# A change to a kernel

A Trainium2 kernel in Tile for eight cores. Each change is traced through the code before it is run; then its result is given, and at the end why.

## The inputs

From the reference program:

~~~python
kernel_name = 'mk_adj_resnorm_d1_adj_r2_2981d6'
_drawn_inputs = setup_float32
def setup_float32(seed: int=0):
    np.random.seed(seed)
    _w = jnp.asarray
    def _rec_inputs():
        import jax
        import jax.numpy as jnp
        _gk = jax.random.key(0)
        x = -0.000929 + 1 * jax.random.normal(jax.random.fold_in(_gk, 1), (8192, 64), jnp.float32)
        _w = (1.0 + jnp.arange(8192, dtype=jnp.float32)) ** (-0.5)
        _w = _w / _w.mean()
        _pij = jnp.clip(0.00195312 * _w[:, None] * _w[None, :], 0.0, 1.0)
        _a = jax.random.uniform(jax.random.fold_in(_gk, 2), (8192, 8192)) < _pij
        _a = jnp.logical_or(_a, jnp.eye(8192, dtype=bool))
        _af = _a.astype(jnp.float32)
        _af = _af * jax.random.uniform(jax.random.fold_in(_gk, 3), (8192, 8192), jnp.float32, 0.05, 1)
        adj = _af
        return (x, adj)
    x, adj = _rec_inputs()
    def _L0_gnn_setup():
        import jax, jax.numpy as jnp
        import numpy as np
        N = 8192
        F_IN = 64
        F_OUT = 64
        key = jax.random.key(0)
        k1, k2, k3 = jax.random.split(key, 3)
        inp = jax.random.normal(k1, (N, F_IN), dtype=jnp.float32)
        adj = jax.random.uniform(k2, (N, N), dtype=jnp.float32)
        limit = np.sqrt(6.0 / (F_IN + F_OUT)).astype(np.float32)
        W = jax.random.uniform(k3, (F_IN, F_OUT), dtype=jnp.float32, minval=-limit, maxval=limit)
        b = jnp.zeros((F_OUT,), dtype=jnp.float32)
        return {'input': inp, 'adj': adj, 'W': W, 'b': b}
    _L0_gnn_all = _L0_gnn_setup()
    _L0_gnn_in = {k: v for k, v in _L0_gnn_all.items() if k in ('W', 'b')}
    del _L0_gnn_all
    return {'x': x, 'adj': adj, 'L0_gnn_W': _L0_gnn_in['W'], 'L0_gnn_b': _L0_gnn_in['b']}
def setup_float32(seed=0):
    import zlib
    import numpy as np
    out = dict(_drawn_inputs(seed))
    spreads = {'L0_gnn_b': (0.0, 0.1)}
    factors = {}
    for name, (base, spread) in spreads.items():
        noise = np.random.default_rng([zlib.crc32(name.encode()), seed]).standard_normal(out[name].shape)
        drawn = base * np.exp(spread * noise) if base else spread * noise
        out[name] = jnp.asarray(drawn.astype(out[name].dtype))
    for name, factor in factors.items():
        out[name] = (out[name] * factor).astype(out[name].dtype)
    return out
def setup_inputs():
    return {k: jnp.asarray(v).astype(jnp.bfloat16) for k, v in setup_float32(0).items()}
~~~

## The kernel

This version passes the check below.

~~~python
import concourse.bass as bass
from concourse import mybir
from concourse.libnrt import PhysicalAddress, get_dma_mask_from_physical, logical_to_physical_core_id
from concourse.masks import make_identity
BF = mybir.dt.bfloat16
F32 = mybir.dt.float32
ALU = mybir.AluOpType
ACTF = mybir.ActivationFunctionType
F, R = 64, 8
ROWS = 1024
HALF = 4096
SEG = HALF // 4
P = 128
U = 256
NU = SEG // U
REGIONS = [(0, 4, 0), (512, 2, 4), (768, 1, 6), (896, 1, 7)]
PASSES = [
    (0, (0,), [1, 1, 1, 1]), (1, (0,), [1, 1, 1, 1]), (0, (1, 2, 3), [1, 1, 1, 1]), (1, (1,), [2, 2]), (1, (2,), [2, 2]),
    (1, (3,), [2, 1, 1])]
LAG = {1: (2, 3), 3: (2, 3), 4: (2, 3)}
def input_shard_spec():
    return {"adj": (("core_a", "core_b"), "hbm"), "x": ("hbm", None)}
def kernel(tc, ins, outs):
    nc = tc.nc
    x, adj, W, b = ins["x"], ins["adj"], ins["L0_gnn_W"], ins["L0_gnn_b"]
    out = outs[0]
    pid = nc.gpsimd.partition_id()
    spid = nc.sync.partition_id()
    ET = mybir.EngineType
    NPASS = len(PASSES)
    NTS = [sum(REGIONS[rg][1] for rg in p[1]) for p in PASSES]
    def base(eng, side):
        v = (spid if eng is nc.sync else pid) % 2
        return ROWS * v if side else ROWS - ROWS * v
    with (
        tc.sbuf_pool(name="const", bufs=1) as cp,
        tc.sbuf_pool(name="adjp", bufs=4) as ap_,
        tc.sbuf_pool(name="tsb", bufs=4) as tp,
        tc.sbuf_pool(name="zsb", bufs=2) as zp,
        tc.sbuf_pool(name="small", bufs=4) as sp,
        tc.psum_pool(name="acc", bufs=3) as accp,
        tc.psum_pool(name="fin", bufs=2) as finp,
        tc.psum_pool(name="ht", bufs=1) as htp,
        tc.psum_pool(name="hp", bufs=1) as hpp,
        tc.psum_pool(name="warm", bufs=1) as wp,
    ):
        xs = cp.tile([P, NU, 4, 2, F], BF, name="xs")
        for a in range(4):
            nc.scalar.dma_start(
                out=xs[32 * a:32 * a + 32].rearrange("q u b e f -> q u (b e f)"),
                in_=x[SEG * a:SEG * (a + 1), :].rearrange("(u q g) f -> q u (g f)", u=NU, q=32))
        ident = cp.tile([P, P], BF, name="ident")
        make_identity(nc, ident[:])
        sel = cp.tile([P, 2, R, 32], BF, name="sel")
        nc.gpsimd.memset(sel[:], 0.0)
        for side in range(2):
            for r in range(R):
                if r % 2 == r // 4:
                    a = r % 4 if side else r % 4 ^ 1
                    nc.gpsimd.tensor_copy(sel[:, side, r], ident[:, 32 * a:32 * a + 32])
        WIN = {4: (65, 65 + P), 2: (3, 3 + P), 1: (7, 7 + 2 * P)}
        wins = {}
        for T, (c, w) in WIN.items():
            wins[T] = cp.tile([P, 2, w], BF, name=f"win{T}")
            nc.gpsimd.memset(wins[T][:], 0.0)
            for side in range(2):
                st = 8 // T
                nc.gpsimd.tensor_copy(
                    wins[T][:, side, c:c + 31 * st + 1:st],
                    sel[:, side].rearrange("p r q -> p (r q)")[:, bass.ds(pid * 32, 32)])
        WWb = cp.tile([P, F], BF, name="WWb")
        nc.gpsimd.dma_start(out=WWb[0:F, :], in_=W[:, :])
        nc.gpsimd.dma_start(out=WWb[F:2 * F, :], in_=W[:, :])
        WD = cp.tile([P, P], BF, name="WD")
        nc.gpsimd.memset(WD[:], 0.0)
        for e in range(2):
            nc.gpsimd.dma_start(out=WD[F * e:F * e + F, F * e:F * e + F], in_=W[:, :])
        hs = cp.tile([P, NU, 4, 2, F], BF, name="hs")
        bz = cp.tile([P, 2, 4, F], BF, name="bz")
        nc.gpsimd.memset(bz[:], 0.0)
        for t in range(4):
            nc.gpsimd.dma_start(out=bz[0:1, 1, t], in_=b[:].rearrange("(o f) -> o f", o=1))
        ones = cp.tile([P, P], BF, name="ones")
        nc.gpsimd.memset(ones[:], 1.0)
        eps = cp.tile([P, 1], F32, name="eps")
        nc.gpsimd.memset(eps[:], 1e-5)
        root = cp.tile([P, 1], F32, name="root")
        nc.scalar.activation(root[:], eps[:], ACTF.Sqrt, bias=eps[:], scale=1.0)
        evs = [cp.tile([P, R, REGIONS[0][1], F], BF, name="ev0")[:]]
        obs = [evs[0][:, 0]]
        for i, (r0, T, _) in enumerate(REGIONS[1:]):
            evs.append(nc.dram_tensor(f"ev{i + 1}", [R, P * T, F], BF)[:, :, :])
            obs.append(cp.tile([P, T, F], BF, name=f"ob{i + 1}")[:])
        gate = cp.tile([P, 1], BF, name="gate")
        As = {}
        give = {g: cp.tile([P, NTS[g], F], BF, name=f"give{g}") for g in range(NPASS) if not PASSES[g][0]}
        take = {g: cp.tile([P, NTS[g], F], BF, name=f"take{g}") for g in give}
        GROUPS = [(0, (1, 4)), (0, (4, R))] + [(j, (1, R)) for j in range(1, len(REGIONS))]
        def slot(j, r):
            return evs[j][r, :, :] if j else evs[j][:, r]
        def mine(g, t):
            return obs[PASSES[g][1][0]][:, t, :]
        def tiles(g):
            first = REGIONS[PASSES[g][1][0]]
            return [(rg, REGIONS[rg][2] - first[2], REGIONS[rg][2], REGIONS[rg][1], REGIONS[rg][0] - first[0]) for rg in PASSES[g][1]]
        pieces = [(g, sum(p[2][:i]), n) for g, p in enumerate(PASSES) for i, n in enumerate(p[2])]
        accs, Ts, Zs, XT, fins, mvs = {}, {}, {}, {}, {}, {}
        def piece(g, u0, n):
            NT = NTS[g]
            RB = NT * 4
            if u0 == 0 and g < NPASS - 1:
                accs[g] = accp.tile([P, 512], F32, name="acc")
            A = ap_.tile([P, RB, n * U], BF, name="A")
            for a in range(4):
                c0 = SEG * a + u0 * U
                eng = nc.gpsimd if a == 3 and n * NT == 1 else nc.sync
                side, r0 = PASSES[g][0], REGIONS[PASSES[g][1][0]][0]
                eng.dma_start(
                    out=A[32 * a:32 * a + 32],
                    in_=adj[bass.ds(base(eng, side) + r0, P * NT), c0:c0 + n * U].rearrange("(rb r) c -> r rb c", r=32))
            As[g, u0] = A
            A32 = A[:].bitcast(F32).rearrange("p rb (k q b) -> p rb k b q", k=n, b=4)
            if g < NPASS - 1:
                T = tp.tile([P, RB, n, 4, 32], F32, name="T")
                nc.vector.transpose(T[:].rearrange("p rb k b r -> p (rb k) b r"), A32.rearrange("p rb k b q -> p (rb k) b q"))
            else:
                T = tp.tile([P, n, 4, RB, 32], F32, name="T")
                step = 2 if u0 + n == NU else 4
                if n > 1:
                    nc.vector.transpose(T[:].rearrange("p k b rb r -> p k rb b r"), A32.rearrange("p rb k b q -> p k rb b q"))
                else:
                    for b0 in range(0, 4, step):
                        b_ = slice(b0, b0 + step)
                        nc.vector.transpose(T[:, 0, b_].rearrange("p b rb r -> p rb b r"), A32[:, :, 0, b_])
            Ts[g, u0] = T
        def piece_pe(g, u0, n):
            NR = NTS[g] * P
            if g < NPASS - 1:
                acc = accs[g][:, 0:NR].rearrange("p (rb r) -> p rb r", r=32)
            if g < NPASS - 1:
                Tb = Ts[g, u0][:].bitcast(BF).rearrange("p rb k b (r e) -> p k b e rb r", e=2)
            else:
                Tb = Ts[g, u0][:].bitcast(BF).rearrange("p k b rb (r e) -> p k b e (rb r)", e=2)
            for k in range(n):
                for bb in range(4):
                    for e in range(2):
                        if g == NPASS - 1:
                            nc.tensor.matmul(
                                fins[g][:, 0], lhsT=Tb[:, k, bb, e], rhs=hs[:, u0 + k, bb, e, :],
                                start=False, stop=(u0 + k == NU - 1 and bb == 3 and e == 1))
                            continue
                        nc.tensor.matmul(
                            acc[64 * e:64 * e + 64], lhsT=xs[:, u0 + k, bb, e, :], rhs=Tb[:, k, bb, e],
                            start=(u0 + k == 0 and bb == 0), stop=(u0 + k == NU - 1 and bb == 3))
            if u0 + n == NU and g < NPASS - 1:
                Zs[g] = zp.tile([P, NR], BF, name="Z")
                nc.scalar.copy(Zs[g][:], accs[g][:, 0:NR])
        def h_flip(c):
            xt = htp.tile([P, 4, P], BF, name="xt")
            for i in range(4):
                nc.tensor.transpose(xt[:, i], xs[:, c, i].rearrange("p e f -> p (e f)"), ident[:])
            XT[c] = zp.tile([P, 4, P], BF, name="XT")
            nc.scalar.copy(XT[c][:], xt[:])
        def h_mul(c):
            hp = hpp.tile([P, 4, P], F32, name="hp")
            for i in range(4):
                nc.tensor.matmul(hp[:, i], lhsT=XT[c][:, i], rhs=WD[:], start=True, stop=True)
            nc.scalar.copy(hs[:, c].rearrange("p b e f -> p b (e f)"), hp[:])
        def residual(g):
            side = PASSES[g][0]
            for rg, t0, _, T, _ in tiles(g):
                r0 = REGIONS[rg][0]
                c = WIN[T][0]
                out = fins[g][:, t0:t0 + T].rearrange("p t f -> p (t f)")
                for u in range(r0 // U, (r0 + P * T - 1) // U + 1):
                    for i in range(8 // T):
                        st = c + (U * u - r0) // T * -1 - i
                        nc.tensor.matmul(
                            out, lhsT=wins[T][:, side, st:st + P],
                            rhs=xs[:, u].rearrange("p b e f -> p (b e f)")[:, T * i * F:T * (i + 1) * F], start=False, stop=False)
        def fin_pre(g):
            NT, side = NTS[g], PASSES[g][0]
            fins[g] = finp.tile([P, 4, F], F32, name="fin")
            out = fins[g][:, 0:NT].rearrange("p t f -> p (t f)")
            nc.tensor.matmul(out, lhsT=ones[:], rhs=bz[:, side, 0:NT].rearrange("p t f -> p (t f)"), start=True, stop=False)
            residual(g)
        def fin_take(g):
            NT, k = NTS[g], tiles(g)[0][2]
            t = next(t for t in take if PASSES[g][1][0] in PASSES[t][1])
            k -= tiles(t)[0][2]
            nc.tensor.matmul(
                fins[g][:, 0:NT].rearrange("p t f -> p (t f)"), lhsT=ident[:],
                rhs=take[t][:, k:k + NT].rearrange("p t f -> p (t f)"), start=False, stop=False)
        def fin_w(g):
            if PASSES[g][0]:
                fin_take(g)
            for _, t0, k, T, c0 in tiles(g):
                for t in range(T):
                    nc.tensor.matmul(
                        fins[g][:, t0 + t], lhsT=Zs[g][:, c0 + t:c0 + t + (P - 1) * T + 1:T], rhs=WWb[:], start=False, stop=t0 + t == NTS[g] - 1)
            if not PASSES[g][0]:
                nc.scalar.copy(give[g][:], fins[g][:, 0:NTS[g]])
        junk = wp.tile([P, 512], F32, name="junk")
        def keep_warm(k):
            for _ in range(k):
                nc.tensor.matmul(junk[:], lhsT=ident[:], rhs=hs[:, 0].rearrange("p b e f -> p (b e f)"), start=True, stop=True)
        def fin_stats(g):
            NT = NTS[g]
            mv = sp.tile([P, NT, 2], F32, name="mv")
            st = sp.tile([P, NT, 6], F32, name="st")
            sd = sp.tile([P, NT], F32, name="sd")
            mvs[g] = (mv, st, sd)
            for t in range(NT):
                nc.vector.bn_stats(st[:, t, :], fins[g][:, t])
        def fin_aggr(g):
            mv, st, sd = mvs[g]
            for t in range(NTS[g]):
                nc.vector.bn_aggr(mv[:, t, :], st[:, t, :])
            nc.scalar.activation(sd[:], mv[:, :, 1], ACTF.Sqrt, bias=eps[:], scale=1.0)
        def fin_recip(g):
            mv, st, sd = mvs[g]
            rs = sp.tile([P, NTS[g]], F32, name="rs")
            nc.vector.reciprocal(rs[:], sd[:])
            mvs[g] = (mv, rs)
        def fin_norm(g):
            NT = NTS[g]
            mv, rs = mvs[g]
            nm = sp.tile([P, NT], F32, name="nm")
            nc.vector.scalar_tensor_tensor(nm[:], mv[:, :, 0], -1.0, rs[:], ALU.mult, ALU.mult)
            for t in range(NT):
                nc.scalar.activation(mine(g, t), fins[g][:, t], ACTF.Identity, bias=nm[:, t:t + 1], scale=rs[:, t:t + 1])
        def fin_tail(g):
            mv, st, sd = mvs[g]
            xc = sp.tile([P, F], F32, name="xc")
            nc.vector.tensor_scalar(xc[:], fins[g][:, 0], mv[:, 0, 0:1], None, ALU.subtract)
            fin_recip(g)
            nc.vector.tensor_scalar(mine(g, 0), xc[:], mvs[g][1][:, 0:1], None, ALU.mult)
        def arms():
            for arm in tc.SwitchCoreId([ET.Pool]):
                first, rank = arm.logical - arm.logical % R, arm.logical % R
                phys = [logical_to_physical_core_id(first + r, arm.node_id_4, trn_type="TRN2") for r in range(R)]
                yield arm, rank, phys
        def send(cc, arm, phys, rank, to, dst, src, sem):
            at = PhysicalAddress.from_phys(phys[to], node_id=arm.node_id_4)
            assert at.rid == arm.pa.rid
            cc.remote_dma(dst, src, remote_sem=sem, pid=at.pnc, routing_id=at.rid,
                          dma_engine_mask=get_dma_mask_from_physical(phys[rank], phys[to]))
        def incs(phys, frm, to):
            return sum(bin(get_dma_mask_from_physical(phys[r], phys[to])).count("1") for r in frm)
        with tc.collective(replica_groups=[list(range(8))], shared_outs=evs + [t[:] for t in take.values()], sems=len(GROUPS) + len(take)) as cc:
            with tc.manual_schedule(engines={ET.DVE, ET.PE, ET.Activation, ET.SP}):
                last = {g: max(i for i, p in enumerate(pieces) if p[0] == g) for g in range(NPASS)}
                for i, (g, u0, n) in enumerate(pieces):
                    piece(g, u0, n)
                    for p in range(NPASS - 1):
                        if i == last[p] + 1:
                            fin_w(p)
                            if not PASSES[p][0]:
                                sem = cc.sems[len(GROUPS) + list(take).index(p)]
                                for arm, rank, phys in arms():
                                    send(cc, arm, phys, rank, rank ^ 1, take[p][:], give[p][:], sem)
                                    cc.wait_inc(sem, incs(phys, [rank ^ 1], rank), acquire=[take[p][:]])
                        if i == last[p]:
                            fin_pre(p)
                    if g == NPASS - 1 and u0 == 0:
                        fin_pre(g)
                    if g == NPASS - 1 and u0 + n == NU:
                        fin_take(g)
                    piece_pe(g, u0, n)
                    if g >= NPASS - 3 and u0 < NU // 2:
                        keep_warm(2)
                    if i < 2:
                        for c in (2 * i, 2 * i + 1):
                            h_flip(c)
                            h_mul(c)
                    for p in LAG:
                        if i == last[p] + LAG[p][0]:
                            fin_stats(p)
                            fin_aggr(p)
                        if i == last[p] + LAG[p][1]:
                            fin_recip(p)
                            fin_norm(p)
                fin_stats(NPASS - 1)
                fin_aggr(NPASS - 1)
                fin_tail(NPASS - 1)
            gp, gu, _ = pieces[-3]
            nc.gpsimd.tensor_copy(gate[:], As[gp, gu][:, 0, 0:1])
            for arm, rank, phys in arms():
                if rank == 0:
                    for sem, (j, (lo, hi)) in zip(cc.sems, GROUPS):
                        cc.wait_inc(sem, incs(phys, range(lo, hi), 0), acquire=[slot(j, slice(lo, hi))])
                else:
                    for sem, (j, (lo, hi)) in zip(cc.sems, GROUPS):
                        if lo <= rank < hi:
                            to = slot(j, rank)
                            to = to.rearrange("(p t) f -> p t f", p=P) if j else to
                            send(cc, arm, phys, rank, 0, to, obs[j], sem)
            ov = out[:, :].rearrange("(r n) f -> r n f", r=R)
            def rows(j):
                r0, T, _ = REGIONS[j]
                return ov[:, r0:r0 + P * T, :]
            for lo, hi in ((0, 4), (4, R)):
                nc.sync.dma_start(
                    out=rows(0)[lo:hi].rearrange("r (p t) f -> p r (t f)", p=P),
                    in_=evs[0][:, lo:hi].rearrange("p r t f -> p r (t f)"), cond=(spid == 0))
            for j in range(1, len(REGIONS)):
                nc.sync.dma_start(out=rows(j)[0].rearrange("(p t) f -> p t f", p=P), in_=obs[j], cond=(spid == 0))
            for j in range(1, len(REGIONS)):
                nc.sync.dma_start(
                    out=rows(j)[1:].rearrange("r n f -> r (n f)"),
                    in_=evs[j][1:].rearrange("r n f -> r (n f)"), cond=(spid == 0))
~~~

## The check

Each version is built for the chip and then run in the instruction-level simulator with its race detector on. The run must end, and the outputs must be finite and agree with the reference within bounds. A version can fail by a data race, a semaphore race, a deadlock, NaN or inf, wrong values, a read of memory that it has not written, or a refusal by the build. The simulator fills memory that was never written with NaN and refuses most reads of bytes that still belong to an earlier tile. Tile gives a tile its slot at its first write; tiles of one tag take their slots in the order in which the code first writes them, while other ready work may be reordered; a deadlock over slots is found when the kernel is built. The race detector takes semaphore waits and drains, with what follows from them, as order. Queue order serves between TensorE's matmuls and transposes, except in the row-tile case below; on another engine it does not order a compute instruction's write after an earlier compute instruction's read, whatever the distance. It also counts as data races, when nothing orders them, two engines on one PSUM bank and 32-partition quadrant, reads included; two matmuls from different row tiles of one tiling mode into one bank and quadrant; and two Pool instructions in which different Q7 cores both read or both write the same 16 partitions, the cores being counted from each operand's start partition. A wait on an engine's compute instruction covers its earlier compute instructions. Most reads of SBUF or PSUM bytes last written under another tensor's name are refused, padding included.

## Change 1, to the kernel above

~~~diff
--- before.py
+++ after.py
@@ -17,7 +17,7 @@
 PASSES = [
     (0, (0,), [1, 1, 1, 1]), (1, (0,), [1, 1, 1, 1]), (0, (1, 2, 3), [1, 1, 1, 1]), (1, (1,), [2, 2]), (1, (2,), [2, 2]),
     (1, (3,), [2, 1, 1])]
-LAG = {1: (2, 3), 3: (2, 3), 4: (2, 3)}
+LAG = {1: 2, 3: 2}
 def input_shard_spec():
     return {"adj": (("core_a", "core_b"), "hbm"), "x": ("hbm", None)}
 def kernel(tc, ins, outs):
@@ -38,8 +38,8 @@
         tc.sbuf_pool(name="tsb", bufs=4) as tp,
         tc.sbuf_pool(name="zsb", bufs=2) as zp,
         tc.sbuf_pool(name="small", bufs=4) as sp,
-        tc.psum_pool(name="acc", bufs=3) as accp,
-        tc.psum_pool(name="fin", bufs=2) as finp,
+        tc.psum_pool(name="acc", bufs=2) as accp,
+        tc.psum_pool(name="fin", bufs=3) as finp,
         tc.psum_pool(name="ht", bufs=1) as htp,
         tc.psum_pool(name="hp", bufs=1) as hpp,
         tc.psum_pool(name="warm", bufs=1) as wp,
@@ -113,7 +113,7 @@
             A = ap_.tile([P, RB, n * U], BF, name="A")
             for a in range(4):
                 c0 = SEG * a + u0 * U
-                eng = nc.gpsimd if a == 3 and n * NT == 1 else nc.sync
+                eng = nc.gpsimd if n * NT == 1 and a >= (2 if u0 == NU - 1 else 3) else nc.sync
                 side, r0 = PASSES[g][0], REGIONS[PASSES[g][1][0]][0]
                 eng.dma_start(
                     out=A[32 * a:32 * a + 32],
@@ -203,7 +203,7 @@
         junk = wp.tile([P, 512], F32, name="junk")
         def keep_warm(k):
             for _ in range(k):
-                nc.tensor.matmul(junk[:], lhsT=ident[:], rhs=hs[:, 0].rearrange("p b e f -> p (b e f)"), start=True, stop=True)
+                nc.tensor.matmul(junk[:], lhsT=ident[:], rhs=xs[:, 0].rearrange("p b e f -> p (b e f)"), start=True, stop=True)
         def fin_stats(g):
             NT = NTS[g]
             mv = sp.tile([P, NT, 2], F32, name="mv")
@@ -217,24 +217,36 @@
             for t in range(NTS[g]):
                 nc.vector.bn_aggr(mv[:, t, :], st[:, t, :])
             nc.scalar.activation(sd[:], mv[:, :, 1], ACTF.Sqrt, bias=eps[:], scale=1.0)
-        def fin_recip(g):
+        def fin_neg(g):
             mv, st, sd = mvs[g]
-            rs = sp.tile([P, NTS[g]], F32, name="rs")
-            nc.vector.reciprocal(rs[:], sd[:])
-            mvs[g] = (mv, rs)
+            ng = sp.tile([P, NTS[g]], F32, name="ng")
+            nc.scalar.activation(ng[:], mv[:, :, 0], ACTF.Identity, scale=-1.0)
+            mvs[g] = (ng, sd)
+        def fin_act(g):
+            xc = sp.tile([P, F], F32, name="xc")
+            sm, ng, sq, sd = (sp.tile([P, 1], F32, name=k) for k in ("sm", "ng", "sq", "sd"))
+            nc.scalar.activation(xc[:], fins[g][:, 0], ACTF.Identity, accum_out=sm[:])
+            nc.scalar.activation(ng[:], sm[:], ACTF.Identity, scale=-1.0 / F)
+            nc.scalar.activation(xc[:], fins[g][:, 0], ACTF.Square, bias=ng[:], accum_out=sq[:])
+            nc.scalar.activation(sd[:], sq[:], ACTF.Sqrt, bias=eps[:], scale=1.0 / F)
+            mvs[g] = (ng, sd)
         def fin_norm(g):
             NT = NTS[g]
-            mv, rs = mvs[g]
+            ng, sd = mvs[g]
+            rs = sp.tile([P, NT], F32, name="rs")
             nm = sp.tile([P, NT], F32, name="nm")
-            nc.vector.scalar_tensor_tensor(nm[:], mv[:, :, 0], -1.0, rs[:], ALU.mult, ALU.mult)
+            nc.vector.reciprocal(rs[:], sd[:])
+            for t in range(NT):
+                nc.scalar.activation(nm[:, t:t + 1], ng[:, t:t + 1], ACTF.Identity, scale=rs[:, t:t + 1])
             for t in range(NT):
                 nc.scalar.activation(mine(g, t), fins[g][:, t], ACTF.Identity, bias=nm[:, t:t + 1], scale=rs[:, t:t + 1])
         def fin_tail(g):
             mv, st, sd = mvs[g]
             xc = sp.tile([P, F], F32, name="xc")
             nc.vector.tensor_scalar(xc[:], fins[g][:, 0], mv[:, 0, 0:1], None, ALU.subtract)
-            fin_recip(g)
-            nc.vector.tensor_scalar(mine(g, 0), xc[:], mvs[g][1][:, 0:1], None, ALU.mult)
+            rs = sp.tile([P, 1], F32, name="rs")
+            nc.vector.reciprocal(rs[:], sd[:])
+            nc.vector.tensor_scalar(mine(g, 0), xc[:], rs[:], None, ALU.mult)
         def arms():
             for arm in tc.SwitchCoreId([ET.Pool]):
                 first, rank = arm.logical - arm.logical % R, arm.logical % R
@@ -260,30 +272,34 @@
                                 for arm, rank, phys in arms():
                                     send(cc, arm, phys, rank, rank ^ 1, take[p][:], give[p][:], sem)
                                     cc.wait_inc(sem, incs(phys, [rank ^ 1], rank), acquire=[take[p][:]])
-                        if i == last[p]:
+                        if i == last[p] and p < NPASS - 2:
                             fin_pre(p)
-                    if g == NPASS - 1 and u0 == 0:
-                        fin_pre(g)
-                    if g == NPASS - 1 and u0 + n == NU:
+                    for p in LAG:
+                        if i == last[p] + LAG[p]:
+                            fin_stats(p)
+                            fin_aggr(p)
+                            fin_neg(p)
+                        if i == last[p] + LAG[p] + 1:
+                            fin_norm(p)
+                    if i == last[NPASS - 2] + 1:
+                        fin_act(NPASS - 2)
+                    if i == len(pieces) - 1:
+                        fin_norm(NPASS - 2)
+                    if g == NPASS - 1 and u0 == NU // 2:
                         fin_take(g)
                     piece_pe(g, u0, n)
-                    if g >= NPASS - 3 and u0 < NU // 2:
-                        keep_warm(2)
+                    if g == NPASS - 3:
+                        fin_pre(g + 1 + (u0 > 0))
+                    if i < len(pieces) - 2 and i != last[NPASS - 2]:
+                        keep_warm(3 if NTS[g] > 2 else 1)
                     if i < 2:
                         for c in (2 * i, 2 * i + 1):
                             h_flip(c)
                             h_mul(c)
-                    for p in LAG:
-                        if i == last[p] + LAG[p][0]:
-                            fin_stats(p)
-                            fin_aggr(p)
-                        if i == last[p] + LAG[p][1]:
-                            fin_recip(p)
-                            fin_norm(p)
                 fin_stats(NPASS - 1)
                 fin_aggr(NPASS - 1)
                 fin_tail(NPASS - 1)
-            gp, gu, _ = pieces[-3]
+            gp, gu, _ = pieces[-2]
             nc.gpsimd.tensor_copy(gate[:], As[gp, gu][:, 0, 0:1])
             for arm, rank, phys in arms():
                 if rank == 0:
@@ -303,9 +319,13 @@
                 nc.sync.dma_start(
                     out=rows(0)[lo:hi].rearrange("r (p t) f -> p r (t f)", p=P),
                     in_=evs[0][:, lo:hi].rearrange("p r t f -> p r (t f)"), cond=(spid == 0))
+            def own(j):
+                nc.sync.dma_start(out=rows(j)[0].rearrange("(p t) f -> p t f", p=P), in_=obs[j], cond=(spid == 0))
+            own(1)
             for j in range(1, len(REGIONS)):
-                nc.sync.dma_start(out=rows(j)[0].rearrange("(p t) f -> p t f", p=P), in_=obs[j], cond=(spid == 0))
-            for j in range(1, len(REGIONS)):
+                if j == 2:
+                    own(2)
+                    own(3)
                 nc.sync.dma_start(
                     out=rows(j)[1:].rearrange("r n f -> r (n f)"),
                     in_=evs[j][1:].rearrange("r n f -> r (n f)"), cond=(spid == 0))
~~~

### Trace

**Step 1. The hunks, in order.**
- `LAG` becomes `{1: 2, 3: 2}`; pass 4 leaves the table.
- PSUM pools: `acc` 3 to 2, `fin` 2 to 3.
- `piece`: when `n * NT == 1`, the last piece sends a = 2 and 3 through the gpsimd queue.
- `keep_warm` streams `xs[:, 0]` instead of `hs[:, 0]`.
- `fin_recip` goes; `fin_neg` and `fin_act` come. `fin_norm` builds `nm` on ScalarE; `fin_tail` takes its own `rs`. New tags in `small`: `ng`, `sm`, `sq`.
- Main loop: `fin_pre` for passes 4 and 5 moves to pieces 12 and 13, LAG work moves ahead of `piece_pe`, `fin_take(5)` moves a piece earlier, `keep_warm` runs more often.
- `gate` reads `pieces[-2]`.
- Output DMAs are reordered through `own`.

**Step 2. Piece numbering.** NU = 4. Pass 0 is pieces 0–3, pass 1 is 4–7, pass 2 is 8–11, pass 3 is 12–13, pass 4 is 14–15, and pass 5 is 16 (u0=0, n=2), 17 (u0=2), 18 (u0=3). So `last` = 3, 7, 11, 13, 15, 18.

**Step 3. PSUM space and `acc` slots.** Banks: 2 + 3 + 1 + 1 + 1 = 8, which is all of PSUM. The first writes of `acc` come at pieces 0, 4, 8, 12, 14. `acc` for pass 2 takes the slot of pass 0, whose last reader is `nc.scalar.copy(Zs[g][:], accs[g][:, 0:NR])` at piece 3. Pass 3 follows pass 1's copy at piece 7, and pass 4 follows pass 2's at piece 11. Each release lies earlier in program order, so two slots suffice.

**Step 4. Do the three `fin` slots cycle?** Is each pass's `fin_pre` issued exactly once? `if i == last[p] and p < NPASS - 2` gives passes 0, 1, 2, 3 at pieces 3, 7, 11, 13. `fin_pre(g + 1 + (u0 > 0))` under `g == NPASS - 3` gives pass 4 at piece 12 and pass 5 at piece 13, after `piece_pe`. First-write order: 0, 1, 2, 4, 3, 5.
- fin4 takes fin0's slot; the last use of fin0 is the `give` copy in `fin_w(0)` at piece 4.
- fin3 takes fin1's; the last use is `fin_norm(1)` at piece 10.
- fin5 takes fin2's; the last use is the `give` copy at piece 12, before piece 13.
No slot waits on later work, so there is no cycle.

**Step 5. Are the accumulation groups intact?** Pass 5: `start=True` at piece 13 on columns 0–63, residual matmuls, `piece_pe` at 16 with `start=False`, `fin_take(5)` at 17, then 17 and 18 ending with the stop. Nothing else opens in that bank meanwhile: fin3, fin4, `acc` and `junk` have their own. The page on PSUM in the Trainium skill says `first_mm` clears only the bank it writes, so the long open group keeps its bits. Pass 4: start at 12, `fin_w(4)` at 16 adds the take and the W product. Both groups sum the same terms as before.

**Step 6. Early `fin_take(5)`.** It reads `take[2]` at k = 7 − 4 = 3. The send and `cc.wait_inc(..., acquire=[take[p][:]])` are issued at piece 12. `fin_take(3)` at piece 14 already needs the same tile, so piece 17 adds no new wait.

**Step 7. LAG work and who writes what.** Pass 1: `fin_w(1)` at 8, stats, aggregate and negate at 9, norm at 10. Pass 3: `fin_w(3)` at 14, stats at 15, norm at 16. Within a piece the `fin_w` loop precedes the LAG loop. `fin_neg` sets `mvs[g] = (ng, sd)` after `fin_aggr` wrote `sd`; `fin_norm` unpacks two. Pass 5 skips `fin_neg`, so `fin_tail` unpacks three and finds `sd` written by `fin_aggr`. Unpacking agrees everywhere.

**Step 8. `fin_act(4)` at piece 16.** It follows `fin_w(4)` of the same piece. Values: `sm` = Σx, `ng` = −Σx/64, `sq` = Σ(x − mean)², `sd` = sqrt(sq/64 + eps). This is population variance, as the bn path gives. `xc` is written twice on ScalarE and `sm` is read at once; Tile sets a semaphore wait for each such dependence. Does the second accumulation start clean? The Trainium skill's ScalarE tables page says the accumulator output sums along the free dim; it does not say a sum carries over between instructions. A small residue of risk stays. PSUM input and fp32 [P,1] operands are legal on ScalarE.

**Step 9. `fin_norm`.** `nm[:, t]` = ng·rs = −mean/sd, then `rs*x + nm`. All NT columns of `nm` are written before the second loop reads them. For pass 4, `rs` comes from VectorE at piece 18, `sd` from piece 16. Same mathematics as the removed `scalar_tensor_tensor`.

**Step 10. `small` tags.** `sd` is allocated for passes 1, 3, 4, 5: four slots. `ng`: 1, 3, 4. `rs`: 1, 3, 4, 5. `xc`: two. Nothing is recycled, and the growth is a few tiny slots.

**Step 11. `keep_warm`.** It runs for i = 0 to 16 except 15. `xs[:, 0]` is 512 columns over all 128 partitions, filled by the four scalar-queue DMAs and already read by `piece_pe(0)`. One bank, `start=True`, TensorE only; `junk` is never read. At piece 0 `hs` would have been unwritten, but it is no longer the operand.

**Step 12. Pool queue.** Piece 17 puts a=3 there, and piece 18 puts a=2 and 3. `base(eng, side)` picks `pid` for gpsimd, so the address register fits the engine. No cast. Slot for piece 18 is piece 14's, freed by its transpose. Could the final Switch block precede these DMAs and hang? Non-zero ranks send `obs[3]`, which depends through `fin_tail` and the transpose on the piece 18 DMAs, and a conditional block is scheduled as a unit; the DMAs come first.

**Step 13. `gate`.** `As[5, 2]` is wholly written by its four DMAs, and no later `A` tile takes its slot (only piece 18 follows, using 14's). A read beside VectorE's read is harmless.

**Step 14. Outputs.** `own(1)`, peers of region 1, `own(2)`, `own(3)`, peers of 2, peers of 3: every region once, disjoint rows. Sources are `obs` and the acquired `evs`, tracked by Tile.

**Step 15. Weighing.** No fault was found. The riskiest new access is fin5's early start in the slot of fin2; it is closed by `nc.scalar.copy(give[g][:], fins[g][:, 0:NTS[g]])` at piece 12, ahead of piece 13. The accumulator output in `fin_act` is the remaining unknown. The forecast is that the check will be passed.

Verdict before the run: it passes the check (chance of passing: 85 in 100).

### Result

The version passed the check.

## Why change 1 passed

A near version read memory that it had not written, or went out of bounds:

~~~text
concourse.bass_interp.WorkerFailure: Worker process crashed during simulation: 1 (exit code 1), 2 (exit code 1), 3 (exit code 1), 4 (exit code 1), 5 (exit code 1), 6 (exit code 1), 7 (exit code 1), 8 (exit code 1)
Worker 1 raised RuntimeError: Attempt to read data for sbuf tensor hs_167 (id: 14) accessed memory that's uninitialized
(The other workers' errors are in this exception's `raised`, and on stderr.)
~~~

From that version to this one (the hunks that bear on the fault; 6 others are left out):

~~~diff
--- before.py
+++ after.py
@@ -204,5 +204,5 @@
         def keep_warm(k):
             for _ in range(k):
-                nc.tensor.matmul(junk[:], lhsT=ident[:], rhs=hs[:, 0].rearrange("p b e f -> p (b e f)"), start=True, stop=True)
+                nc.tensor.matmul(junk[:], lhsT=ident[:], rhs=xs[:, 0].rearrange("p b e f -> p (b e f)"), start=True, stop=True)
         def fin_stats(g):
             NT = NTS[g]
@@ -261,20 +273,24 @@
                                     send(cc, arm, phys, rank, rank ^ 1, take[p][:], give[p][:], sem)
                                     cc.wait_inc(sem, incs(phys, [rank ^ 1], rank), acquire=[take[p][:]])
-                        if i == last[p]:
+                        if i == last[p] and p < NPASS - 2:
                             fin_pre(p)
                     for p in LAG:
-                        if i == last[p] + LAG[p][0]:
+                        if i == last[p] + LAG[p]:
                             fin_stats(p)
                             fin_aggr(p)
-                        if i == last[p] + LAG[p][1]:
-                            fin_recip(p)
+                            fin_neg(p)
+                        if i == last[p] + LAG[p] + 1:
                             fin_norm(p)
-                    if g == NPASS - 1 and u0 == 0:
-                        fin_pre(g)
-                    if g == NPASS - 1 and u0 + n == NU:
+                    if i == last[NPASS - 2] + 1:
+                        fin_act(NPASS - 2)
+                    if i == len(pieces) - 1:
+                        fin_norm(NPASS - 2)
+                    if g == NPASS - 1 and u0 == NU // 2:
                         fin_take(g)
                     piece_pe(g, u0, n)
-                    if i < len(pieces) - 2:
-                        keep_warm(3 if NTS[g] * n > 2 else 2)
+                    if g == NPASS - 3:
+                        fin_pre(g + 1 + (u0 > 0))
+                    if i < len(pieces) - 2 and i != last[NPASS - 2]:
+                        keep_warm(3 if NTS[g] > 2 else 1)
                     if i < 2:
                         for c in (2 * i, 2 * i + 1):
~~~

The place where it could most easily have broken is `keep_warm`, which `if i < len(pieces) - 2 and i != last[NPASS - 2]:` now runs from piece 0. At piece 0, `NTS[0]` is 4, so three matmuls stream its operand directly after `piece_pe(0, 0, 1)` and before `h_flip` and `h_mul`. The operand is `xs[:, 0]`, filled by the four `nc.scalar.dma_start` loads at the top and already read by `piece_pe`. So a writer stands earlier in the code and Tile has a dependence to wait on.

The near version also warmed from piece 0, three matmuls there too (4 · 1 > 2), but streamed `hs[:, 0]`. The only writer of `hs` is the copy in `h_mul`, first called later in that same iteration. A read coded before any write has nothing to wait for, hence "sbuf tensor hs_167 ... accessed memory that's uninitialized". The message names the tensor, not the instruction, but no other read of `hs` comes before `h_mul`: `piece_pe` reads it only for `g == NPASS - 1`.

In the kernel before the change, `if g >= NPASS - 3 and u0 < NU // 2:` first warmed at piece 12, long after `h_mul(0)`. The rule comes from the message and the code order.

The trace in hindsight. Step 11 decided it: it put the first `keep_warm` at piece 0, found the writer of `xs`, and noted that "At piece 0 `hs` would have been unwritten", which is the near version's fault. Recounted, the 19 pieces, the slot orders for `acc` and `fin`, the four `sd` slots and piece 18 taking piece 14's `A` slot all hold. Step 8 left open whether a second accumulator output starts clean; the pass shows only that in the simulator any carry-over stayed within the check's bounds, and on the chip it is not run.

To carry over. When a filler instruction is moved to an earlier loop trip, find the first writer of each operand it reads and check that this write comes before it in the code on that first trip.
